# A change to a kernel

A Trainium2 kernel in raw Bass. Each change is traced through the code before it is run; then its result is given, and at the end why.

## The inputs

From the reference program:

~~~python
kernel_name = 'mk_cond_resid_d4_seqx_r2_c4d35f'
~~~

The reference program's inputs, by name, type and shape:

~~~text
x: float32 [16, 512, 512]
cond_1024: float32 [16, 512]
L0_cond_W1: float32 [512, 512]
L0_cond_b1: float32 [512]
L0_cond_W2: float32 [512, 512]
L0_cond_b2: float32 [512]
L1_cond_Wx: float32 [512, 512]
L1_cond_Wh: float32 [512, 512]
L1_cond_b: float32 [512]
L2_cond_W_f: float32 [512, 512]
L2_cond_b_f: float32 [512]
L2_cond_W_i: float32 [512, 512]
L2_cond_b_i: float32 [512]
L2_cond_W_h: float32 [512, 512]
L2_cond_b_h: float32 [512]
L3_cond_base_layer: float32 [512, 512]
L3_cond_w1: float32 [512, 512]
L3_cond_b1: float32 [512]
L3_cond_w2: float32 [512, 8192]
L3_cond_b2: float32 [8192]
L3_cond_ln_g: float32 [512]
L3_cond_ln_b: float32 [512]
~~~

## The kernel

This version passes the check below. Parts that the changes do not touch are left out, as marked.

~~~python
from contextlib import ExitStack
import concourse.bass as bass
from concourse import mybir
P = 128
B, T, D = 16, 512, 512
C = D // P
TS = 32
NBLK = T // TS
TOK = B * TS
RANK = 8
PADB = 32
EPS2 = 1e-8
LN_EPS = 1e-5
PIECES = 8
PW = TOK // PIECES
STAGE = 8
F32, F32R, F16, I32 = mybir.dt.float32, mybir.dt.float32r, mybir.dt.float16, mybir.dt.int32
# ... lines 18 to 23 left out
LAST_GROUPS = [("f", 0), ("i", 0), ("c", 0), ("f", 1), ("i", 1), ("c", 1), ("f", 2), ("i", 2), ("f", 3), ("i", 3), ("c", 2), ("c", 3)]
# ... lines 25 to 31 left out
DVE_LATE = {0: [("r", 3, 7)], 1: [("n", 2)], 3: [("n", 3)], 12: [("x1", 0)], 13: [("s", 0)], 14: [("r", 0, 1), ("r", 0, 2)],
            15: [("r", 0, 4), ("r", 0, 5)], 16: [("x1", 1), ("r", 0, 7)], 17: [("s", 1)], 18: [("r", 1, 1), ("r", 1, 2)],
            19: [("r", 1, 4), ("r", 1, 5)], 20: [("x1", 2), ("r", 1, 7)], 21: [("n", 0)], 23: [("s", 2)],
            24: [("x1", 3), ("r", 2, 1)], 25: [("r", 2, 3), ("r", 2, 4)], 26: [("r", 2, 6), ("r", 2, 7)], 27: [("n", 1)], 29: [("s", 3)],
# ... lines 36 to 39 left out
ACT_FIRST = {t: [("w", t - 1)] for t in range(1, W_PIECES + 1)}
for _step, _work in ((2, ("x1h1", 0)), (3, ("x1h1", 1)), (4, ("x1h1", 2)), (5, ("x1h1", 3)), (7, ("mv", 0)), (8, ("mv", 1)), (9, ("mv", 2)),
                     (10, ("mv", 3)), (15, ("x", 0)), (19, ("x", 1)), (23, ("x", 2)), (27, ("x", 3)), (27, ("x1h", 0)), (28, ("x1h", 1)),
                     (29, ("x1h", 2)), (30, ("x1h", 3))):
# ... lines 44 to 50 stand in the diff
    with ExitStack() as keep:
        def sb(name, shape, dt=F32):
            return keep.enter_context(nc.sbuf_tensor(name, shape, dt))
        ident = sb("ident", [P, P])
# ... lines 55 to 58 left out
        xnat = sb("xnat", [P, C, D])
        xnew = sb("xnew", [P, C, TOK])
        xt0 = sb("xt0", [P, C, TOK])
        xw = [sb(f"xw{q}", [P, TS, C, B]) for q in range(2)]
        hbuf = sb("hbuf", [P, TS, C, B])
        wx_hi, wx_lo = sb("wx_hi", [P, C, D], F32R), sb("wx_lo", [P, C, D], F32R)
        gin, nin, xin, braw = [xnew[:], by_chunk(xw[0])], [by_chunk(hbuf), by_chunk(xw[1])], [xt0[:], xnat[:]], xnat[:]
# ... lines 66 to 71 left out
def recurrence(nc, v):
    x, ident, condT = v["x"], v["ident"], v["condT"]
    x2_d, g_d, n_d, xa_d, xb_d = (v[k] for k in "x2_d g_d n_d xa_d xb_d".split())
    xnat, xnew, xw, hbuf, gin, nin, xin, braw, bhi, blo = (v[k] for k in "xnat xnew xw hbuf gin nin xin braw bhi blo".split())
    with ExitStack() as ctx:
# ... lines 77 to 85 left out
        whs = sb("whs", [P, 4])
# ... lines 87 to 93 left out
        x1hi, x1lo = sb("x1hi", [P, C, TOK], F32R), sb("x1lo", [P, C, TOK], F32R)
        with ExitStack() as early:
            stage = [early.enter_context(nc.sbuf_tensor(f"stage{e}", [P, C, D], F32)) for e in range(2)]
# ... lines 97 to 100 left out
        fbuf, ibuf, rbuf = gates[:, 0:2], gates[:, 2:4], gates[:, 4:6]
        gst, nst = gn[:, 0:2], gn[:, 2:4]
        warm = sb("warm", [P, 1])
        bank = [ps(f"bank{i}", [P, TOK]) for i in range(4)]
        trb = [ps(f"trb{i}", [P, TOK]) for i in range(2)]
# ... lines 106 to 113 stand in the diff
            return view.rearrange("p c d -> p (c d)")
        raw = {"1": by_chunk(hbuf), "2": by_chunk(xw[1]), "f": stage[0][:], "i": stage[1][:],
               "c": gates[:, 0:C]}
        wT1, wT2, wx, wh, w1h = xt[1][:], gn[:], xt[0][:], gates[:, 0:C], by_chunk(xw[1])
        ring = [flat(stage[0][:]), flat(stage[1][:]), flat(gates[:, 0:C])]
        c2s = gn
        lr = [rbuf[:, e, :].rearrange("p (r d) -> p r d", r=RANK) for e in range(2)]
        crow, cent, ae = sb("crow", [B, D]), sb("cent", [B, D]), sb("ae", [B, D])
        lng, lnb = sb("lng", [B, D]), sb("lnb", [B, D])
        row = sb("row", [1, 3, D])
        ones = sb("ones", [1, PADB])
        stat = sb("stat", [B, 4])
        aeT = sb("aeT", [P, C, PADB])
        sg, hg, zs = (sb(s, [P, P]) for s in ("sg", "hg", "zs"))
        hT, hgT = sb("hT", [P, C, PADB]), sb("hgT", [P, C, PADB])
        (d_cond, d_w1, d_w2, d_wx, d_wh, d_f, d_i, d_c, d_rows, d_ln, d_h1, d_bias, d_c2) = (
            sem("p_" + s) for s in "d_cond d_w1 d_w2 d_wx d_wh d_f d_i d_c d_rows d_ln d_h1 d_bias d_c2".split())
        d_ring, d_lr = [sem(f"p_d_ring{e}") for e in range(3)], [sem(f"p_d_lr{e}") for e in range(2)]
        (s_id, s_one, s_pad, s_cols, s_colsT, s_wt, s_w1T, s_w1Tv, s_w2T, s_w2Tv, s_z, s_zc, s_v, s_sg, s_turn, s_turned, s_ln, s_ae,
         s_mx, s_amx, s_wh, s_wxh, s_wxl, s_wt3, s_w3h, s_w3l, s_hyp, s_lr) = (
            sem("p_" + s) for s in ("s_id s_one s_pad s_cols s_colsT s_wt s_w1T s_w1Tv s_w2T s_w2Tv s_z s_zc s_v s_sg s_turn s_turned s_ln s_ae "
                                    "s_mx s_amx s_wh s_wxh s_wxl s_wt3 s_w3h s_w3l s_hyp s_lr").split())
        d_x2, d_last = v["d_x2"], v["d_last"]
        d_x, d_early, d_base = (sem("r_" + s) for s in "d_x d_early d_base".split())
        s_b2, s_bh, s_lowd = (sem("r_" + s) for s in "s_b2 s_bh s_lowd".split())
        d_g, d_n = ([sem(f"r_d_{s}{e}") for e in range(2)] for s in "gn")
        (s_tr, s_x1, s_x1h, s_x1l, s_mv, s_xp, s_xw, s_rec, s_pre0, s_pre, s_h, s_hs, s_x2, s_x2h, s_x2l, s_f, s_i, s_c, s_fs, s_is,
         s_gs, s_r, s_fr, s_in, s_g, s_n, s_h0) = (
            sem("r_" + s) for s in ("s_tr s_x1 s_x1h s_x1l s_mv s_xp s_xw s_rec s_pre0 s_pre s_h s_hs s_x2 s_x2h s_x2l s_f s_i s_c s_fs s_is "
                                    "s_gs s_r s_fr s_in s_g s_n s_h0").split())
        UP = C
        def cnt(j, per, pos):
            i, q = j
            return i * (2 * per) + (q * per + pos)
        def nxt(j):
            return (j[0], 1) if j[1] == 0 else (j[0] + 1, 0)
        def prv(j):
            return (j[0], 0) if j[1] == 1 else (j[0] - 1, 1)
        FIRST, LAST = (0, 0), (NBLK // 2 - 1, 1)
        def first(j, n=0):
            return isinstance(j[0], int) and 2 * j[0] + j[1] == n
        block = ctx.enter_context(nc.Block())
# ... lines 156 to 163 stand in the diff
            def spill_x2(b):
                sp.wait_ge(s_x2, cnt(b, C, C))
                for m in range(C):
                    spill(x2_d, xt[b[1]][:, m, :], b, m, d_x2)
# ... lines 168 to 172 left out
            def middle(j, ahead):
                for m in range(2):
                    spill_gn(prv(j), m)
# ... lines 176 to 178 left out
            def head(j):
                spill_x2(prv(j))
                for m in range(2, C):
                    spill_gn(prv(prv(j)), m)
            def weight(dst, src, done):
                sp.dma_start(dst, src.rearrange("(c p) d -> p c d", p=P)).then_inc(done, 16)
            def as_row(src):
                return src.rearrange("(a d) -> a d", a=1)
# ... lines 187 to 193 left out
            def factors_out(g):
                sp.wait_ge(s_lr, g + 1)
                for e in range(C):
                    src, d0 = lr[g % 2][e * PADB:e * PADB + B], (g % 2 * C + e) * (D // RANK)
                    if g < 2:
                        sp.dma_start(xa_d[:, :, d0:d0 + D // RANK].rearrange("r b d -> b r d"), src).then_inc(d_lr[g % 2], 16)
                    else:
                        for copy in range(2):
# ... lines 202 to 213 stand in the diff
            sp.wait_ge(s_wt, 2 * C)
            weight(w1h, v["w1"], d_h1)
            weight(raw["f"], v["Wf"], d_f)
            weight(raw["i"], v["Wi"], d_i)
            sp.wait_ge(s_tr, C)
            load_x(TS)
            sp.wait_ge(s_wh, 8)
            sp.wait_ge(s_z, 3)
            weight(raw["c"], v["Wc"], d_c)
            for k, w in (("f", "bf"), ("i", "bi"), ("c", "bc")):
                sp.dma_start(bias[k][:], v[w].rearrange("(c p) -> p c", p=P), allow_slow_non_contiguous=True).then_inc(d_bias, 16)
            for g in range(C):
                for e in range(C):
                    q = g * C + e
                    sp.dma_start(c2s[e * PADB:(e + 1) * PADB, g, :],
                                 as_row(v["c2"][q * D:(q + 1) * D]).to_broadcast([PADB, D])).then_inc(d_c2, 16)
            sp.wait_ge(s_tr, C * 2)
            load_x(2 * TS)
# ... lines 232 to 239 left out
            with sp.Fori(0, NBLK // 2 - 2) as i:
                for j, ahead in (((i, 1), 4), ((i + 1, 0), 5)):
                    middle(j, i * (2 * TS) + ahead * TS)
                    head(nxt(j))
            i = NBLK // 2 - 2
# ... lines 245 to 247 left out
            head(LAST)
            middle(LAST, None)
            sp.wait_ge(d_x2, 16 * C * (NBLK - 1))
            spill_x2(LAST)
            weight(braw, v["base"], d_base)
            for m in range(2, C):
                spill_gn(prv(LAST), m)
            for e in range(2):
                sp.wait_ge(d_g[e], 16 * (C // 2 * (NBLK - 1) + 1))
                sp.wait_ge(d_n[e], 16 * (C // 2 * (NBLK - 1) + 1))
            early = T - TS
            for b, dst, src in ((0, gin, g_d), (0, nin, n_d), (0, xin, x2_d), (1, gin, g_d), (1, nin, n_d)):
                sp.dma_start(dst[b][:, :, 0:early], src[b, :, :, 0:early]).then_inc(d_early, 16)
            for m in range(C):
                sp.wait_ge(s_g, cnt(LAST, C, UP + m + 1))
# ... lines 263 to 269 stand in the diff
        @block.tensor
# ... lines 271 to 277 stand in the diff
                if a == C - 1:
                    done.then_inc(s_tr, 1)
            def step(j, t):
                pe.wait_ge(s_hs, cnt(j, TS, t + 1))
# ... lines 282 to 292 left out
            def bank_free(j, n, prep):
                b = prv(j) if not first(j) else None
                kind, m = GROUPS[n - 4]
                if n < 4:
                    if first(j):
                        pe.wait_ge(s_w3l, 2 * C + n + 1)
                    elif first(j, 1) and n < 2:
# ... lines 300 to 314 left out
            def group_part(n, lo, hi, p, b):
                kind, m = GROUPS[n]
                if lo == 0:
                    if kind == "x":
                        pe.wait_ge(s_x1h, cnt(p, C, C))
                        pe.wait_ge(s_x1l, cnt(p, C, C))
# ... lines 321 to 324 left out
                for e in range(lo, hi):
                    last = nc.tensor.matmul(bank[n % 4][:], mms[e][0], mms[e][1], start=(e == 0), stop=(e == GM - 1))
                if hi == GM:
                    last.then_inc({"x": s_xp, "f": s_f, "i": s_i, "c": s_c}[kind], 1)
            def weight_piece(n):
# ... lines 330 to 333 left out
                    pe.wait_ge(s_xw, C)
                else:
                    pe.wait_ge(s_w3l, n - C + 1)
                turn_weight(raw[k], n % C, bank[n % 4], s_wt3)
# ... lines 338 to 343 stand in the diff
                    pe.wait_ge(s_lr, g - 1)
                for e in range(C):
                    last = nc.tensor.matmul(lrp[g][e * PADB:(e + 1) * PADB, :], hgT[:, k, :], ring[u % 3][:, e * D:(e + 1) * D],
                                            start=(k == 0), stop=(k == C - 1), tile_position=(0, e * PADB))
                last.then_inc(s_hyp, 1)
            def first_block():
# ... lines 350 to 355 stand in the diff
                    if t < W_PIECES:
                        weight_piece(t)
                    if TR_STEP <= t < TR_STEP + C * C:
                        transpose((1, 0), (t - TR_STEP) // C, (t - TR_STEP) % C)
                    if t >= X_STEP and at < C * GM:
                        n, begin = at // GM, at % GM
                        if begin == 0:
                            bank_free(FIRST, n, True)
# ... lines 364 to 367 left out
            def steps(j, lo, hi, l2=True, prep=True):
                b = prv(j) if not first(j) else None
# ... lines 370 to 382 left out
            def rows_to_cols(src, n):
                if n:
                    pe.wait_ge(s_colsT, n)
                for c in range(C):
                    last = nc.tensor.transpose(cols[:, c, :], src[:, c * P:(c + 1) * P], ident[0:B, 0:B])
                last.then_inc(s_cols, 1)
            def turn_weight(src, c, dst, done):
                for r in range(C):
                    last = nc.tensor.transpose(dst[:, r * P:(r + 1) * P], src[:, r, c * P:(c + 1) * P], ident[:])
                last.then_inc(done, 1)
            def dense(lhs, w, n, z=z):
                for c in range(C):
                    for e in range(C):
                        last = nc.tensor.matmul(z[e * PADB:(e + 1) * PADB, :], lhs[:, c, :], w[:, c, e * P:(e + 1) * P],
                                                start=(c == 0), stop=(c == C - 1 and n is None), tile_position=(0, e * PADB))
                for e in range(C if n is not None else 0):
                    last = nc.tensor.matmul(z[e * PADB:(e + 1) * PADB, :], ones[:], row[:, n, e * P:(e + 1) * P],
                                            start=False, stop=True, tile_position=(0, e * PADB))
                last.then_inc(s_z, 1)
            def turn(src):
                nc.tensor.transpose(turned, src[:], ident[:]).then_inc(s_turn, 1)
            pe.wait_ge(s_id, 2)
            pe.wait_ge(d_cond, 16)
            rows_to_cols(crow, 0)
# ... lines 407 to 415 stand in the diff
            pe.wait_ge(s_one, 1)
            dense(condT, wT1, 0)
            pe.wait_ge(d_w2, 16)
            for c in range(C):
                turn_weight(raw["2"], c, bank[c], s_wt)
            pe.wait_ge(s_v, 1)
            turn(hg)
            pe.wait_ge(s_turned, 1)
# ... lines 424 to 435 stand in the diff
            pe.wait_ge(s_wxl, C)
            for k in range(C):
                pe.wait_ge(s_x1h, k + 1)
                for m in range(C):
# ... lines 440 to 445 stand in the diff
            dense(aeT, w1h, 2, z3)
            pe.wait_ge(s_x1l, C)
            for m in range(C):
                for k in range(C):
                    last = nc.tensor.matmul(bank[m][:], split["x"][0][:, k, m * P:(m + 1) * P], x1lo[:, k, :], start=False, stop=(k == C - 1))
                last.then_inc(s_xp, 1)
                if m == 1:
                    pe.wait_ge(s_zc, 1)
# ... lines 454 to 463 stand in the diff
                for j in ((i, 1), (i + 1, 0)):
                    steps(j, HEAD, TS)
                    steps(nxt(j), 0, HEAD)
            steps(LAST, HEAD, TS, prep=False)
            for n, (kind, m) in enumerate(LAST_GROUPS):
                if n < C:
                    left_by_pass(n, LAST)
                else:
                    before, chunk = LAST_GROUPS[n - C]
                    pe.wait_ge({"f": s_fs, "i": s_is, "c": s_n}[before], cnt(LAST, C, UP + chunk + 1))
                for e in range(2 * C):
                    if n == 0 and e % 2 == 0:
                        pe.wait_ge(s_x2h, cnt(LAST, C, e // 2 + 1))
                    nc.tensor.matmul(bank[n % 4][:], split[kind][e % 2][:, e // 2, m * P:(m + 1) * P], x2hi[:, e // 2, :], start=(e == 0), stop=False)
                if n == 0:
                    pe.wait_ge(s_x2l, cnt(LAST, C, C // 2))
                    pe.wait_ge(s_lowd, C // 2)
                for k in range(C):
                    last = nc.tensor.matmul(bank[n % 4][:], split[kind][0][:, k, m * P:(m + 1) * P], x2lo[:, k, :], start=False, stop=(k == C - 1))
                last.then_inc({"f": s_f, "i": s_i, "c": s_c}[kind], 1)
        @block.scalar
        def _(act):
            unscale = act.alloc_register("unscale")
            def sigmoid_table():
                nc.scalar.activation(warm[:], ident[:, 0:1], ACT.Sigmoid)
            def tanh(j, t):
                act.wait_ge(s_pre, cnt(j, TS, t + 1))
                if t % STAGE == 0 and not first(j):
                    act.wait_ge(s_x2, cnt(prv(j), C, t // STAGE + 1))
                nc.scalar.activation(hs[:, :, 0, :], pre[:], ACT.Tanh, scale=unscale).then_inc(s_h, 1)
                nc.scalar.activation(hbuf[:, t], pre[:], ACT.Tanh, scale=unscale).then_inc(s_h, 1)
            def x1_high(p, m):
                act.wait_ge(s_x1, cnt(p, C, m + 1))
                if not first(p):
                    act.wait_ge(s_xp, cnt(prv(p), C, C))
                nc.scalar.copy(x1hi[:, m, :], xnew[:, m, :]).then_inc(s_x1h, 1)
            def move(p, m):
# ... lines 501 to 503 left out
                act.wait_ge(s_x1, cnt(p, C, m + 1))
                nc.scalar.copy(xt[p[1]][:, m, :], xnew[:, m, :]).then_inc(s_mv, 1)
# ... lines 506 to 509 left out
            def input_products(p, m):
                act.wait_ge(s_xp, cnt(p, C, m + 1))
                nc.scalar.activation(xw[p[1]][:, :, m, :].rearrange("p t b -> p b t"), bank[m][:].rearrange("p (b t) -> p b t", t=TS),
                                     ACT.Identity, bias=sbx[:, m:m + 1], scale=whs[:, 2:3]).then_inc(s_xw, 1)
            def gate(b, kind, m, n=None):
# ... lines 515 to 518 left out
                nc.scalar.activation(buf[:, m % 2, :], bank[n % 4][:], ACT.Sigmoid, bias=bias[kind][:, m:m + 1]).then_inc(done, 1)
# ... lines 520 to 527 left out
            def weight_high(n):
                act.wait_ge(s_wt3, n + 1)
                nc.scalar.copy(split["fic"[n // C]][0][:, n % C, :], bank[n % 4][:]).then_inc(s_w3h, 1)
# ... lines 531 to 544 left out
            def steps(j, lo, hi, l2=True, prep=True):
                b = prv(j) if not first(j) else None
                for t in range(lo, hi):
                    tanh(j, t)
                    for kind, m in ACT_WORK.get(t, []):
# ... lines 550 to 559 left out
                        elif kind == "g" and t < HEAD and l2 and not first(j):
                            forget_share(prv(b), m)
                        elif kind == "g" and t >= HEAD and l2:
                            forget_share(b, m)
            act.wait_ge(s_ln, 2)
            nc.scalar.activation(ae[:], cent[:], ACT.Square, accum_out=stat[:, 1:2]).then_inc(s_ln, 1)
            act.wait_ge(s_ln, 4)
            nc.scalar.activation(stat[:, 3:4], stat[:, 2:3], ACT.Sqrt).then_inc(s_ln, 1)
            for c in (0, 2):
                act.wait_ge(s_wt, c + 1)
                nc.scalar.copy(wT1[:, c, :], bank[c][:]).then_inc(s_w1T, 1)
            act.wait_ge(s_z, 1)
            nc.scalar.activation(sg[:], z, ACT.Sigmoid).then_inc(s_sg, 1)
            for c in (0, 2):
                act.wait_ge(s_wt, C + c + 1)
                nc.scalar.copy(wT2[:, c, :], bank[c][:]).then_inc(s_w2T, 1)
            act.wait_ge(d_wx, 16)
            for c in range(C):
                nc.scalar.copy(split["x"][0][:, c, :], wx[:, c, :]).then_inc(s_wxh, 1)
            act.wait_ge(s_z, 2)
            act.wait_ge(s_v, 1)
            nc.scalar.activation(sg[:], z, ACT.Sigmoid).then_inc(s_sg, 1)
            for m in range(C):
                x1_high(FIRST, m)
            act.wait_ge(s_wxl, C)
            for m in range(C):
                move(FIRST, m)
            act.wait_ge(s_z, 4)
            act.wait_ge(s_turned, 1)
            nc.scalar.activation(hg[:], z3, ACT.Gelu).then_inc(s_sg, 1)
            sigmoid_table()
            act.wait_ge(s_wh, 8)
            act.reg_load(unscale, whs[0:1, 3:4].bitcast(I32))
            for m in range(C):
                input_products(FIRST, m)
            act.wait_ge(d_bias, 64)
            first_block()
            steps((0, 1), 0, HEAD, l2=False)
            with act.Fori(0, NBLK // 2 - 1) as i:
                sigmoid_table()
                for j in ((i, 1), (i + 1, 0)):
                    steps(j, HEAD, TS)
                    steps(nxt(j), 0, HEAD)
            sigmoid_table()
            steps(LAST, HEAD, TS, prep=False)
            for m in range(C):
                x2_high(LAST, m)
            forget_share(prv(LAST), C - 1)
            for kind, m in LAST_GROUPS[:-2]:
                if kind != "c":
                    gate(LAST, kind, m, LAST_GROUPS.index((kind, m)))
                if kind == "i" and m:
                    forget_share(LAST, m - 1)
# ... lines 613 to 616 left out
            forget_share(LAST, C - 1)
            act.wait_ge(d_early, 80)
            act.wait_ge(s_g, UP + C * NBLK)
            for b in range(2):
                nc.scalar.copy(gin[b][:, :, T - TS:], g_last[:, :, b * TS:(b + 1) * TS])
        @block.gpsimd
        def _(pool):
            def x1_low(p, m):
                pool.wait_ge(s_x1h, cnt(p, C, m + 1))
                nc.gpsimd.tensor_tensor(x1lo[:, m, :], xnew[:, m, :], x1hi[:, m, :].bitcast(F32), ALU.subtract).then_inc(s_x1l, 1)
            def x2_low(b, m):
                pool.wait_ge(s_x2h, cnt(b, C, m + 1))
                nc.gpsimd.tensor_tensor(x2lo[:, m, :], xt[b[1]][:, m, :], x2hi[:, m, :].bitcast(F32), ALU.subtract).then_inc(s_x2l, 1)
            def add_h(j, s):
                pool.wait_ge(s_h, cnt(j, 2 * TS, 2 * STAGE * (s + 1)))
                if s == 0:
                    pool.wait_ge(s_mv, cnt(j, C, C))
                xs = xt[j[1]][:].rearrange("p c (b t) -> p c b t", t=TS)[:, :, :, s * STAGE:(s + 1) * STAGE]
                nc.gpsimd.tensor_tensor(xs, xs, hbuf[:, s * STAGE:(s + 1) * STAGE].rearrange("p t c b -> p c b t"), ALU.add).then_inc(s_x2, 1)
# ... lines 636 to 641 stand in the diff
            def head(j, l2=True):
                b = prv(j)
                if l2:
                    shares(prv(b), C - 1)
                for m in range(C):
                    x2_low(b, m)
            def middle(j, l2=True, prep=True):
                p = nxt(nxt(j))
                b = prv(j) if not first(j) else None
# ... lines 651 to 654 left out
                if l2:
                    shares(b, 0)
                if prep:
                    x1_low(p, 1)
                if l2:
                    shares(b, 1)
# ... lines 661 to 665 left out
                if l2:
                    shares(b, 2)
                add_h(j, 3)
            nc.gpsimd.memset(ident[:], 0.0).then_inc(s_id, 1)
            nc.gpsimd.memset(ones[:], 1.0).then_inc(s_one, 1)
            pool.wait_ge(s_id, 1)
            nc.gpsimd.affine_select(out=ident[:], in_=ident[:], compare_op=ALU.not_equal, fill=1.0, base=0,
                                    pattern=[[-1, P]], channel_multiplier=1).then_inc(s_id, 1)
# ... lines 674 to 680 stand in the diff
            for m in range(C):
                x1_low((0, 1), m)
            middle(FIRST, l2=False)
            head((0, 1), l2=False)
            with pool.Fori(0, NBLK // 2 - 1) as i:
# ... lines 686 to 688 left out
            middle(LAST, prep=False)
            for m in range(C // 2):
                x2_low(LAST, m)
            shares(prv(LAST), C - 1)
            for m in range(C - 1):
# ... lines 694 to 707 stand in the diff
                dve.wait_ge(s_fs, cnt(b, C, UP + m + 1))
                dve.wait_ge(s_is, cnt(b, C, UP + m + 1))
                dve.wait_ge(s_in, cnt(b, C, UP + m - 1))
                dve.wait_ge(s_fr, cnt(b, C, UP + m - 1))
                nc.vector.scalar_tensor_tensor(rbuf[:, m % 2, :], fbuf[:, m % 2, :], EPS2, ibuf[:, m % 2, :], ALU.add, ALU.add).then_inc(s_gs, 1)
            def recip(b, m, e, n=1):
                if e == 0:
                    dve.wait_ge(s_gs, cnt(b, C, m + 1))
                piece = rbuf[:, m % 2, e * PW:(e + n) * PW]
                nc.vector.reciprocal(piece, piece).then_inc(s_r, n)
            def new_info(b, m, n=None):
                n = GROUPS.index(("c", m)) if n is None else n
                dve.wait_ge(s_c, cnt(b, C, UP + m + 1))
                dve.wait_ge(s_in, cnt(b, C, UP + m + 1))
                if first(b, NBLK - 1):
                    dst = n_last[:, m, :]
                else:
                    dve.wait_ge(d_n[m % 2], cnt(b, 16 * C // 2, 16 * (m // 2) + 16))
                    dst = nst[:, m % 2, :]
                nc.vector.scalar_tensor_tensor(dst, bank[n % 4][:], bias["c"][:, m:m + 1], ibuf[:, m % 2, :],
                                               ALU.add, ALU.mult).then_inc(s_n, 1)
            def work(j, t, item, l2, prep):
                kind, m = item[0], item[1]
# ... lines 731 to 733 left out
                elif l2 and (t >= HEAD or not first(j)):
# ... lines 735 to 737 left out
                    elif kind == "r":
                        recip(b, m, item[2])
                    else:
                        new_info(b, m)
            def weight_low(n):
                dve.wait_ge(s_w3h, n + 1)
                nc.vector.tensor_tensor(split["fic"[n // C]][1][:, n % C, :], bank[n % 4][:], split["fic"[n // C]][0][:, n % C, :].bitcast(F32),
                                        ALU.subtract).then_inc(s_w3l, 1)
            def factors(g):
# ... lines 747 to 750 left out
                nc.vector.tensor_tensor(lr[g % 2], lrp[g][:].rearrange("p (d r) -> p r d", r=RANK),
                                        c2s[:, g, :].rearrange("p (d r) -> p r d", r=RANK), ALU.add).then_inc(s_lr, 1)
            def first_work(item):
                if item[0] == "w":
                    weight_low(item[1])
                elif item[0] == "x11":
                    x1_gated((0, 1), item[1])
                elif item[0] == "x1":
# ... lines 759 to 764 stand in the diff
            def steps(j, lo, hi, l2=True, prep=True, early=DVE_EARLY, late=DVE_LATE, work=work):
                for t in range(lo, hi):
                    if t == 0:
                        dve.wait_ge(s_xw, cnt(j, C, C))
                    dve.wait_ge(s_rec, cnt(j, TS, t + 1))
                    nc.vector.tensor_tensor(pre0[:], rec[:, :, 0, :], xw[j[1]][:, t], ALU.add).then_inc(s_pre0, 1)
                    dve.wait_ge(s_pre0, cnt(j, TS, t + 1))
                    nc.vector.tensor_tensor(pre[:], rec[:, :, 1, :], pre0[:], ALU.add).then_inc(s_pre, 1)
                    for item in early.get(t, []):
                        work(j, t, item, l2, prep)
                    dve.wait_ge(s_h, cnt(j, 2 * TS, 2 * t + 2))
                    nc.vector.tensor_tensor(hs[:, :, 1, :], hbuf[:, t], hs[:, :, 0, :], ALU.subtract).then_inc(s_hs, 1)
                    for item in late.get(t, []):
                        work(j, t, item, l2, prep)
            nc.vector.memset(condT[:], 0.0).then_inc(s_pad, 1)
            nc.vector.memset(aeT[:], 0.0).then_inc(s_pad, 1)
            nc.vector.memset(hs[:], 0.0).then_inc(s_hs, 1)
            for n, s in enumerate((s_c, s_fs, s_is, s_fr, s_in, s_g, s_n)):
                nc.vector.memset(pre0[:, 0, n:n + 1], 0.0).then_inc(s, UP)
            for n, s in enumerate(d_g + d_n):
                nc.vector.memset(pre0[:, 1, n:n + 1], 0.0).then_inc(s, 16)
            dve.wait_ge(d_cond, 16)
            nc.vector.tensor_reduce(stat[:, 0:1], crow[:], axis=AX.X, op=ALU.add).then_inc(s_ln, 1)
            dve.wait_ge(s_ln, 1)
            nc.vector.scalar_tensor_tensor(cent[:], stat[:, 0:1].to_broadcast([B, D]), -1.0 / D, crow[:], ALU.mult, ALU.add).then_inc(s_ln, 1)
            dve.wait_ge(s_cols, 1)
            dve.wait_ge(s_pad, 2)
            nc.vector.tensor_copy(condT[:, :, 0:B], cols).then_inc(s_colsT, 1)
            dve.wait_ge(s_ln, 3)
# ... lines 794 to 809 stand in the diff
            nc.vector.tensor_copy(hT[:].rearrange("p c b -> p (c b)"), turned).then_inc(s_turned, 1)
# ... lines 811 to 824 stand in the diff
            nc.vector.tensor_scalar(whs[:, 0:1], whs[:, 2:3], 2.0 ** -100, 2.0 ** 120, ALU.max, ALU.min).then_inc(s_wh, 1)
            dve.wait_ge(s_wh, 2)
            nc.vector.tensor_scalar(whs[:, 3:4], whs[:, 0:1], 2.0 ** -14, None, ALU.mult).then_inc(s_wh, 1)
            nc.vector.tensor_scalar(whs[:, 1:2].bitcast(I32), whs[:, 0:1].bitcast(I32), -1, 254 << 23, ALU.mult, ALU.add).then_inc(s_wh, 1)
            dve.wait_ge(s_wh, 4)
            nc.vector.tensor_scalar(whs[:, 2:3], whs[:, 1:2], 2.0 ** 14, None, ALU.mult).then_inc(s_wh, 1)
            dve.wait_ge(s_wh, 5)
            nc.vector.tensor_scalar(wh_hi[:], wh, whs[:, 2:3], None, ALU.mult).then_inc(s_wh, 1)
            dve.wait_ge(s_wh, 6)
            nc.vector.scalar_tensor_tensor(wh_lo[:], wh, whs[:, 2:3], wh_hi[:], ALU.mult, ALU.subtract).then_inc(s_wh, 1)
            dve.wait_ge(s_z, 3)
            nc.vector.tensor_copy(zs[:], z).then_inc(s_zc, 1)
            dve.wait_ge(d_bias, 16)
# ... lines 838 to 845 stand in the diff
            dve.wait_ge(s_h0, 1)
            steps(FIRST, 0, TS, early=DVE_FIRST_EARLY, late=DVE_FIRST_LATE, work=lambda j, t, item, l2, prep: first_work(item))
            steps((0, 1), 0, HEAD, early={}, late=DVE_SECOND_LATE, work=lambda j, t, item, l2, prep: first_work(item))
            with dve.Fori(0, NBLK // 2 - 1) as i:
                for j in ((i, 1), (i + 1, 0)):
                    steps(j, HEAD, TS)
                    steps(nxt(j), 0, HEAD)
            steps(LAST, HEAD, TS, prep=False)
            for m in range(C // 2, C):
                dve.wait_ge(s_x2h, cnt(LAST, C, m + 1))
                nc.vector.tensor_tensor(x2lo[:, m, :], xt[1][:, m, :], x2hi[:, m, :].bitcast(F32), ALU.subtract).then_inc(s_lowd, 1)
            for t in range(HEAD):
                for item in DVE_EARLY.get(t, []) + DVE_LATE.get(t, []):
                    work(nxt(LAST), t, item, True, False)
            dve.wait_ge(d_base, 16)
            for c in range(C):
                at = slice(c * P, (c + 1) * P)
                nc.vector.scalar_tensor_tensor(braw[:, c, at], ident[:], 2.0, braw[:, c, at], ALU.mult, ALU.add).then_inc(s_b2, 1)
            for m in range(C):
                gate_sum(LAST, m)
                recip(LAST, m, 0, PIECES)
                if m == 0:
# ... lines 868 to 876 stand in the diff
                nc.vector.tensor_copy(nin[b][:, :, T - TS:], n_last[:, :, b * TS:(b + 1) * TS])
def tail(nc, v):
    condT, out, ident = v["condT"], v["out"], v["ident"]
    gin, nin, xin, bhi, blo = (v[k] for k in "gin nin xin bhi blo".split())
    x2_d, g_d, n_d, xa_d, xb_d, d_x2, d_last = (v[k] for k in "x2_d g_d n_d xa_d xb_d d_x2 d_last".split())
    with ExitStack() as ctx:
# ... lines 883 to 911 left out
        d_g, d_n, d_x, d_xb = ([sem(f"t_d_{s}{q}") for q in range(2)] for s in ("g", "n", "x", "xb"))
# ... lines 913 to 917 left out
        def cnt(b, per, pos):
            i, q = b
            return i * (2 * per) + (q * per + pos)
# ... lines 921 to 928 left out
        def _(sp):
            streams = ((gin, g_d, d_g), (nin, n_d, d_n), (xin, x2_d, d_x))
            def load(q, b):
                for dst, src, done in streams:
                    sp.dma_start(dst[q], src[bass.ds(b, 1)].rearrange("a p c t -> (a p) c t")).then_inc(done[q], 16)
            def load_factor(q, b):
                for g in range(3):
                    sp.dma_start(grp(xbr[q], g), xb_d[bass.ds(b, 1), :, :].rearrange("a r d -> (a r) d")).then_inc(d_xb[q], 16)
# ... lines 937 to 944 left out
            def store(b):
                for t in range(NT):
                    sp.wait_ge(s_o, cnt(b, NT, NT + t + 1))
                    sp.dma_start(out[bass.ds(number(b), 1), t * P:(t + 1) * P, :].rearrange("a p d -> (a p) d"), oout[:, t, :]).then_inc(d_out[t], 16)
            sp.dma_start(xar[:], xa_d.rearrange("r b d -> (r b) d")).then_inc(d_xa, 16)
            sp.wait_ge(d_x2, 16 * C * NBLK)
            sp.dma_start(xin[1], x2_d[1]).then_inc(d_x[1], 16)
# ... lines 952 to 968 left out
        def _(dve):
            def scans(b, m, first=False):
# ... lines 971 to 975 left out
                nc.vector.tensor_tensor_scan(Sb[:, m % 2, ::-1], gin[q][:, m, ::-1], zero[:], 1.0, ALU.mult, ALU.add).then_inc(s_S, 1)
                if m >= 2 or not first:
                    dve.wait_ge(s_xp, cnt(b, C, m - 1))
                nc.vector.tensor_tensor_scan(Pb[:, m % 2, :], gin[q][:, m, :], zero[:], condT[:, m, bass.ds(number(b), 1)],
                                             ALU.mult, ALU.add).then_inc(s_P, 1)
            def sum_u(b, m):
                dve.wait_ge(s_u, cnt(b, C, m + 1))
                nc.vector.tensor_tensor_scan(U[b[1]][:, m, :], one[:], U[b[1]][:, m, :], 0.0, ALU.mult, ALU.add).then_inc(s_H, 1)
            def add_sum(b, m):
                dve.wait_ge(s_xp, cnt(b, C, m + 1))
                dve.wait_ge(s_H, cnt(b, C, m + 1))
                nc.vector.tensor_tensor(X[b[1]][:, m, :], X[b[1]][:, m, :], U[b[1]][:, m, :], ALU.add).then_inc(s_x3, 1)
            def x3_low(b, m):
                dve.wait_ge(s_x3h, cnt(b, C, m + 1))
                nc.vector.tensor_tensor(x3lo[b[1]][:, m, :], X[b[1]][:, m, :], x3hi[b[1]][:, m, :].bitcast(F32), ALU.subtract).then_inc(s_lowd, 1)
            def factor_low(b):
                dve.wait_ge(s_xbh, cnt(b, 1, 1))
                nc.vector.tensor_tensor(grp(xbs[b[1]], 1), grp(xbr[b[1]], 1), grp(xbs[b[1]], 1).bitcast(F32), ALU.subtract).then_inc(s_xbl, 1)
            def y_low(b):
                dve.wait_ge(s_yh, cnt(b, 1, 1))
                nc.vector.tensor_tensor(grp(ys[b[1]], 2), grp(yp[b[1]], 2), grp(ys[b[1]], 2).bitcast(F32), ALU.subtract).then_inc(s_yl, 1)
# ... lines 997 to 1013 left out
            for m in range(C):
                scans((0, 0), m, True)
                dve.wait_ge(s_P, m + 1)
                dve.wait_ge(d_x[0], 16)
                nc.vector.tensor_tensor(X[0][:, m, :], xin[0][:, m, :], Pb[:, m % 2, :], ALU.add).then_inc(s_xp, 1)
            dve.wait_ge(s_xah, 1)
            nc.vector.tensor_tensor(xa[:, :, :, RANK:PAIR], xat[:].rearrange("p c r b -> p c b r"),
                                    xa[:, :, :, 0:RANK].bitcast(F32), ALU.subtract).then_inc(s_xal, 1)
# ... lines 1022 to 1030 left out
        def _(pool):
            def times_n(b, m):
# ... lines 1033 to 1036 left out
                nc.gpsimd.tensor_tensor(U[q][:, m, :], nin[q][:, m, :], Sb[:, m % 2, :], ALU.mult).then_inc(s_u, 1)
            def add_P(b, m):
                q = b[1]
                if m == 0:
                    pool.wait_ge(d_x[q], b[0] * 16 + 16)
                pool.wait_ge(s_P, cnt(b, C, m + 1))
                nc.gpsimd.tensor_tensor(X[q][:, m, :], xin[q][:, m, :], Pb[:, m % 2, :], ALU.add).then_inc(s_xp, 1)
            def x3_low(b, m):
                pool.wait_ge(s_x3h, cnt(b, C, m + 1))
                nc.gpsimd.tensor_tensor(x3lo[b[1]][:, m, :], X[b[1]][:, m, :], x3hi[b[1]][:, m, :].bitcast(F32), ALU.subtract).then_inc(s_lowp, 1)
# ... lines 1047 to 1071 left out
        def _(act):
# ... lines 1073 to 1080 left out
            def factor_groups(b):
                nc.scalar.copy(xag[b[1]][:].rearrange("p c (g r) -> p c g r", r=GRP)[:, :, :, 0:PAIR],
                               xa[:, :, bass.ds(number(b), 1), :].to_broadcast([P, C, 3, PAIR])).then_inc(s_xag, 1)
# ... lines 1084 to 1168 left out
~~~

## The check

Each version is built for the chip and then run in the instruction-level simulator with its race detector on. The run must end, and the outputs must be finite and agree with the reference within bounds. A version can fail by a data race, a semaphore race, a deadlock, NaN or inf, wrong values, a read of memory that it has not written, or a refusal by the build. The simulator fills memory that was never written with NaN and refuses most reads of bytes that still belong to an earlier tile.

## Change 1, to the kernel above

~~~diff
--- before.py
+++ after.py
@@ -44,7 +44,7 @@
     ACT_FIRST.setdefault(_step, []).append(_work)
 DVE_FIRST_EARLY = {m + 1: [("x11", m)] for m in range(C)}
 DVE_FIRST_LATE = {t: [("w", t - 2)] for t in range(2, W_PIECES + 2)}
-for _step, _work in ((12, ("x1", 0)), (16, ("l", 0)), (17, ("x1", 1)), (20, ("x1", 2)), (21, ("l", 1)), (24, ("x1", 3)), (26, ("l", 2)), (31, ("l", 3))):
+for _step, _work in ((3, ("hgT",)), (12, ("x1", 0)), (16, ("l", 0)), (17, ("x1", 1)), (20, ("x1", 2)), (21, ("l", 1)), (24, ("x1", 3)), (26, ("l", 2)), (31, ("l", 3))):
     DVE_FIRST_LATE.setdefault(_step, []).append(_work)
 DVE_SECOND_LATE = {3: [("lout",)]}
 def build(nc, x, cond, W1, b1, W2, b2, Wx, Wh, bx, Wf, bf, Wi, bi, Wc, bc, base, w1, c1, w2, c2, ln_g, ln_b, out):
@@ -106,8 +106,8 @@
         recb, aux = ps("recb", [P, TOK]), ps("aux", [P, TOK])
         rec = recb[:, 0:C * 2 * B].rearrange("p (c a b) -> p c a b", c=C, a=2)
         turned = recb[:, 2 * P:3 * P]
+        lrp = [aux, bank[0], aux, bank[1]]
         z3 = trb[0][:, 0:P]
-        lrp = [aux, bank[0], aux, bank[1]]
         z = aux[:, 0:P]
         cols = aux[:, P:P + C * B].rearrange("p (c b) -> p c b", c=C)
         def flat(view):
@@ -156,8 +156,8 @@
         @block.sync
         def _(sp):
             def load_x(t0):
-                for b in range(B):
-                    sp.dma_start(xnat[b % 4 * TS:(b % 4 + 1) * TS, b // 4, :], x[b, bass.ds(t0, TS), :]).then_inc(d_x, 16)
+                for a in range(C):
+                    sp.dma_start(xnat[:, a, :], x[a * P // TS:(a + 1) * P // TS, bass.ds(t0, TS), :]).then_inc(d_x, 16)
             def spill(dst, src, b, m, done):
                 sp.dma_start(dst[:, :, m, bass.ds(b[0] * (2 * TS) + b[1] * TS, TS)].rearrange("b p t -> p b t"),
                              src.rearrange("p (b t) -> p b t", t=TS)).then_inc(done, 16)
@@ -202,12 +202,12 @@
                             sp.dma_start(xb_d[:, copy * RANK:(copy + 1) * RANK, d0:d0 + D // RANK], src).then_inc(d_lr[g % 2], 16)
             sp.dma_start(crow[:], v["cond"]).then_inc(d_cond, 16)
             weight(raw["1"], v["W1"], d_w1)
+            weight(raw["2"], v["W2"], d_w2)
+            for n, k in enumerate(("b1", "b2", "c1")):
+                sp.dma_start(row[:, n, :], as_row(v[k])).then_inc(d_rows, 16)
+            weight(wx, v["Wx"], d_wx)
             for dst, k in ((lng, "ln_g"), (lnb, "ln_b")):
                 sp.dma_start(dst[:], as_row(v[k]).to_broadcast([B, D])).then_inc(d_ln, 16)
-            for n, k in enumerate(("b1", "b2", "c1")):
-                sp.dma_start(row[:, n, :], as_row(v[k])).then_inc(d_rows, 16)
-            weight(raw["2"], v["W2"], d_w2)
-            weight(wx, v["Wx"], d_wx)
             load_x(0)
             weight(wh, v["Wh"], d_wh)
             sp.dma_start(sbx[:], v["bx"].rearrange("(c p) -> p c", p=P), allow_slow_non_contiguous=True).then_inc(d_bias, 16)
@@ -263,7 +263,7 @@
                 spill(g_d, g_last[:, m, :], LAST, m, d_last)
                 sp.wait_ge(s_n, cnt(LAST, C, UP + m + 1))
                 spill(n_d, n_last[:, m, :], LAST, m, d_last)
-            sp.wait_ge(d_x, 16 * B * (NBLK + 1))
+            sp.wait_ge(d_x, 16 * C * (NBLK + 1))
             for e in range(2):
                 sp.wait_ge(d_lr[e], 16 * C * 3)
             sp.wait_ge(d_bias, 64)
@@ -271,7 +271,7 @@
         def _(pe):
             def transpose(p, m, a):
                 if m == 0 and a == 0:
-                    pe.wait_ge(d_x, cnt(p, 16 * B, 16 * B))
+                    pe.wait_ge(d_x, cnt(p, 16 * C, 16 * C))
                 if a == 0 and (m >= 2 or not first(p)):
                     pe.wait_ge(s_x1, cnt(p, C, m - 1))
                 done = nc.tensor.transpose(trb[m % 2][:, a * P:(a + 1) * P], xnat[:, a, m * P:(m + 1) * P], ident[:])
@@ -338,6 +338,8 @@
             def factor_piece(u):
                 g, k = u // C, u % C
                 pe.wait_ge(d_ring[u % 3], 16 * (u // 3 + 1))
+                if u == 0:
+                    pe.wait_ge(s_turned, 4)
                 if k == 0 and g % 2:
                     pe.wait_ge(s_xw, C + g // 2 + 1)
                 elif k == 0 and g:
@@ -350,6 +352,9 @@
                 at = 0
                 for t in range(TS):
                     step(FIRST, t)
+                    if t == 1:
+                        pe.wait_ge(s_sg, 3)
+                        nc.tensor.transpose(z, hg[:], ident[:]).then_inc(s_turn, 1)
                     if t < C:
                         for a in range(C):
                             transpose((0, 1), t, a)
@@ -407,9 +412,7 @@
             pe.wait_ge(d_w1, 16)
             for c in range(C):
                 turn_weight(raw["1"], c, bank[c], s_wt)
-            pe.wait_ge(s_ae, 1)
-            rows_to_cols(ae, 1)
-            pe.wait_ge(s_colsT, 2)
+            pe.wait_ge(s_colsT, 1)
             pe.wait_ge(s_w1T, 2)
             pe.wait_ge(s_w1Tv, 2)
             pe.wait_ge(d_rows, 48)
@@ -424,12 +427,11 @@
             pe.wait_ge(s_w2T, 2)
             pe.wait_ge(s_w2Tv, 2)
             dense(hT, wT2, 1)
-            for m in range(2):
-                for a in range(C):
-                    transpose(FIRST, m, a)
             pe.wait_ge(s_sg, 2)
             turn(sg)
-            for m in range(2, C):
+            pe.wait_ge(s_ae, 1)
+            rows_to_cols(ae, 1)
+            for m in range(C):
                 for a in range(C):
                     transpose(FIRST, m, a)
             pe.wait_ge(s_wxh, C)
@@ -440,6 +442,7 @@
                     for e, w in enumerate(split["x"]):
                         nc.tensor.matmul(bank[m][:], w[:, k, m * P:(m + 1) * P], x1hi[:, k, :], start=(k == 0 and e == 0), stop=False)
             pe.wait_ge(d_wh, 16)
+            pe.wait_ge(s_colsT, 2)
             dense(condT, wh, None)
             pe.wait_ge(d_h1, 16)
             pe.wait_ge(s_x1, C)
@@ -454,10 +457,8 @@
                     pe.wait_ge(s_turned, 2)
                     turn(zs)
             pe.wait_ge(s_sg, 3)
+            pe.wait_ge(s_wh, 8)
             pe.wait_ge(s_turned, 3)
-            turn(hg)
-            pe.wait_ge(s_wh, 8)
-            pe.wait_ge(s_turned, 4)
             first_block()
             steps((0, 1), 0, HEAD)
             with pe.Fori(0, NBLK // 2 - 1) as i:
@@ -636,6 +637,9 @@
             def shares(b, m):
                 pool.wait_ge(s_r, cnt(b, C * PIECES, PIECES * (m + 1)))
                 nc.gpsimd.tensor_tensor(ibuf[:, m % 2, :], ibuf[:, m % 2, :], rbuf[:, m % 2, :], ALU.mult).then_inc(s_in, 1)
+                forget_part(b, m)
+            def forget_part(b, m):
+                pool.wait_ge(s_r, cnt(b, C * PIECES, PIECES * (m + 1)))
                 nc.gpsimd.tensor_tensor(fbuf[:, m % 2, :], fbuf[:, m % 2, :], rbuf[:, m % 2, :], ALU.mult).then_inc(s_fr, 1)
             def first_end(dst, src, b):
                 nc.gpsimd.tensor_copy(dst[:, :, T - TS:], src[:, :, b * TS:(b + 1) * TS])
@@ -674,7 +678,7 @@
             for c in range(C):
                 pool.wait_ge(s_wxh, c + 1)
                 nc.gpsimd.tensor_tensor(split["x"][1][:, c, :], wx[:, c, :], split["x"][0][:, c, :].bitcast(F32), ALU.subtract).then_inc(s_wxl, 1)
-            for m in range(C):
+            for m in range(2):
                 x1_low(FIRST, m)
             pool.wait_ge(s_mx, 1)
             nc.gpsimd.partition_all_reduce(whs[:, 1:2], whs[:, 0:1], P, bass.bass_isa.ReduceOp.max).then_inc(s_amx, 1)
@@ -694,14 +698,14 @@
                 shares(LAST, m)
             pool.wait_ge(d_early, 80)
             first_end(xin[0], xt[1], 0)
-            shares(LAST, C - 1)
+            forget_part(LAST, C - 1)
         @block.vector
         def _(dve):
             def x1_gated(p, m):
                 dve.wait_ge(s_tr, cnt(p, C, m + 1))
                 if not first(p):
                     dve.wait_ge(s_mv, cnt(prv(p), C, m + 1))
-                    dve.wait_ge(s_x1l, cnt(prv(p), C, m + 1))
+                    dve.wait_ge(s_x1l, cnt(prv(p), C, C if first(p, 1) else m + 1))
                 nc.vector.tensor_tensor(xnew[:, m, :].rearrange("p (b t) -> p b t", t=TS), trb[m % 2][:].rearrange("p (b t) -> p b t", t=TS),
                                         gate2[:, m, :].unsqueeze(2).to_broadcast([P, B, TS]), ALU.mult).then_inc(s_x1, 1)
             def gate_sum(b, m):
@@ -759,6 +763,9 @@
                     x1_gated((1, 0), item[1])
                 elif item[0] == "l":
                     factors(item[1])
+                elif item[0] == "hgT":
+                    dve.wait_ge(s_turn, 4)
+                    nc.vector.tensor_copy(hgT[:].rearrange("p c b -> p (c b)"), z).then_inc(s_turned, 1)
                 else:
                     for e in range(2):
                         dve.wait_ge(d_lr[e], 16 * C * 3)
@@ -794,16 +801,9 @@
             nc.vector.tensor_scalar(stat[:, 2:3], stat[:, 1:2], 1.0 / D, LN_EPS, ALU.mult, ALU.add).then_inc(s_ln, 1)
             dve.wait_ge(s_ln, 5)
             nc.vector.reciprocal(stat[:, 0:1], stat[:, 3:4]).then_inc(s_ln, 1)
-            dve.wait_ge(s_ln, 6)
-            dve.wait_ge(d_ln, 32)
-            nc.vector.scalar_tensor_tensor(cent[:], cent[:], stat[:, 0:1], lng[:], ALU.mult, ALU.mult).then_inc(s_ln, 1)
-            dve.wait_ge(s_ln, 7)
-            nc.vector.tensor_tensor(ae[:], cent[:], lnb[:], ALU.add).then_inc(s_ae, 1)
             for c in (1, 3):
                 dve.wait_ge(s_wt, c + 1)
                 nc.vector.tensor_copy(wT1[:, c, :], bank[c][:]).then_inc(s_w1Tv, 1)
-            dve.wait_ge(s_cols, 2)
-            nc.vector.tensor_copy(aeT[:, :, 0:B], cols).then_inc(s_colsT, 1)
             dve.wait_ge(s_sg, 1)
             nc.vector.tensor_tensor(hg[:], z, sg[:], ALU.mult).then_inc(s_v, 1)
             dve.wait_ge(s_turn, 1)
@@ -811,14 +811,24 @@
             for c in (1, 3):
                 dve.wait_ge(s_wt, C + c + 1)
                 nc.vector.tensor_copy(wT2[:, c, :], bank[c][:]).then_inc(s_w2Tv, 1)
+            dve.wait_ge(s_ln, 6)
+            dve.wait_ge(d_ln, 32)
+            nc.vector.scalar_tensor_tensor(cent[:], cent[:], stat[:, 0:1], lng[:], ALU.mult, ALU.mult).then_inc(s_ln, 1)
+            dve.wait_ge(s_ln, 7)
+            nc.vector.tensor_tensor(ae[:], cent[:], lnb[:], ALU.add).then_inc(s_ae, 1)
             dve.wait_ge(s_turn, 2)
             by_batch = turned.rearrange("p (c b) -> p c b", c=C)[:, :, 0:B]
             nc.vector.tensor_scalar(gate2[:], by_batch, 2.0, None, ALU.add).then_inc(s_turned, 1)
+            dve.wait_ge(s_cols, 2)
+            nc.vector.tensor_copy(aeT[:, :, 0:B], cols).then_inc(s_colsT, 1)
             dve.wait_ge(s_turned, 2)
             for m in range(C):
                 x1_gated(FIRST, m)
             dve.wait_ge(d_wh, 16)
             nc.vector.tensor_reduce(whs[:, 0:1], wh, axis=AX.XY, op=ALU.max, apply_absolute_value=True).then_inc(s_mx, 1)
+            for m in range(2, C):
+                dve.wait_ge(s_x1h, m + 1)
+                nc.vector.tensor_tensor(x1lo[:, m, :], xnew[:, m, :], x1hi[:, m, :].bitcast(F32), ALU.subtract).then_inc(s_x1l, 1)
             dve.wait_ge(s_amx, 1)
             nc.vector.tensor_scalar(whs[:, 2:3].bitcast(I32), whs[:, 1:2].bitcast(I32), 0x7F800000, None, ALU.bitwise_and).then_inc(s_wh, 1)
             dve.wait_ge(s_wh, 1)
@@ -838,8 +848,6 @@
             nc.vector.tensor_scalar(sbx[:], sbx[:], whs[:, 2:3], None, ALU.mult).then_inc(s_wh, 1)
             dve.wait_ge(s_turn, 3)
             nc.vector.tensor_scalar(h0wh[:], by_batch, whs[:, 2:3], None, ALU.mult).then_inc(s_turned, 1)
-            dve.wait_ge(s_turn, 4)
-            nc.vector.tensor_copy(hgT[:].rearrange("p c b -> p (c b)"), turned).then_inc(s_turned, 1)
             dve.wait_ge(s_xw, C)
             dve.wait_ge(s_turned, 3)
             nc.vector.tensor_tensor(xw[0][:, 0], xw[0][:, 0], h0wh[:], ALU.add).then_inc(s_h0, 1)
@@ -868,9 +876,12 @@
                     for c in range(C):
                         dve.wait_ge(s_bh, c + 1)
                         nc.vector.tensor_tensor(blo[:, c, :], braw[:, c, :], bhi[:, c, :].bitcast(F32), ALU.subtract)
-                if m < 2 or m == C - 1:
-                    for c in ((m,) if m < 2 else (2, 3)):
-                        new_info(LAST, c, LAST_GROUPS.index(("c", c)))
+                if m < 2:
+                    new_info(LAST, m, LAST_GROUPS.index(("c", m)))
+            new_info(LAST, C - 2, LAST_GROUPS.index(("c", C - 2)))
+            dve.wait_ge(s_r, C * PIECES * NBLK)
+            nc.vector.tensor_tensor(ibuf[:, 1, :], ibuf[:, 1, :], rbuf[:, 1, :], ALU.mult).then_inc(s_in, 1)
+            new_info(LAST, C - 1, LAST_GROUPS.index(("c", C - 1)))
             dve.wait_ge(d_early, 80)
             dve.wait_ge(s_n, UP + C * NBLK)
             for b in range(2):
~~~

### Trace

1. Hunks in diff order:
- `DVE_FIRST_LATE` gains `("hgT",)` at step 3.
- `lrp` moves up one line.
- `load_x` becomes 4 DMAs instead of 16, on `d_x`.
- SP load order changes: W2, rows and Wx now precede ln.
- The final `d_x` wait and the PE `transpose` wait scale by C.
- `factor_piece` waits `s_turned` 4.
- `first_block` transposes `hg` into `z` (aux) at t == 1.
- PE preamble: the `ae` turn moves after `turn(sg)`, FIRST transposes follow it, and `s_colsT` 2 is awaited before `dense(condT, wh, None)`. `turn(hg)` goes.
- Pool: `shares` is split, `x1_low(FIRST)` covers m 0..1, and the last share becomes `forget_part`.
- DVE: the `s_x1l` wait changes, an hgT branch is added, the ln/ae block and aeT copy move, x1lo 2..3 is added, and the end block changes.

2. `load_x`: `x[a * P // TS:(a + 1) * P // TS, bass.ds(t0, TS), :]` gives batches 0..3 for a=0 and 12..15 for a=3. Partition order is 32·(b%4)+t, chunk b//4, as the old loop wrote. The source is [4,32,512] and the destination [128,512]: 65536 elements each, the same row-major order, but different ranks. Does the builder accept that? The batch stride (512·512) and time stride (512) cannot merge, so the source keeps three dims. Every other printed DMA has matching shapes, and the Trainium skill does not say whether unequal ranks are refused. This remains an open risk, with no printed line against it.

3. `d_x` counts: FIRST needs `cnt((0,0),64,64)` = 64, (0,1) needs 128, (1,0) needs 192; each load adds 4·16 = 64. The last wait is 64·17 against the old 256·17, so the number of loads is unchanged. Loads are separated by `s_tr` waits (C, then 2C), so full counts mean landed data. The DMA page of the Trainium skill says only the full multiple of 16 shows that, and these waits ask for it.

4. Moving `ae`. PE's first `dense(condT, wT1, 0)` now needs `s_colsT` 1, which the condT copy increments, so condT is ready and aux is free. Later, PE waits `s_sg` 2, so ACT's read of `z` is over; DVE's read ended at `s_v` 1. Then `rows_to_cols(ae, 1)` writes aux. DVE reads `cols` after `s_cols` 2, and PE's next aux write, `dense(condT, wh, None)`, sits behind `s_colsT` 2. The PSUM page of the Trainium skill forbids two engines in one bank and quadrant at once; each handover here has a wait.

5. Could the new order deadlock? DVE: wT2 copies, ae (`s_ae`), wait `s_turn` 2, gate2, wait `s_cols` 2, aeT, `x1_gated`. PE: `dense(hT, wT2, 1)`, wait `s_sg` 2, turn(sg), wait `s_ae`, rows_to_cols, FIRST transposes. DVE's `s_ae` precedes its `s_turn` 2 wait, and depends only on `s_ln` 6 and `d_ln`, whose loads no wait blocks. Transpose m=2 waits `s_x1` 1, from `x1_gated(FIRST, 0)`, which needs `s_tr` 1. No cycle.

6. `recb`: gate2 reads `turned` after `s_turn` 2, and PE rewrites it in `turn(zs)` after `s_turned` 2. h0wh gives `s_turned` 3, awaited by PE before `first_block` writes `rec`. Closed.

7. The hg transpose. ACT's Gelu reads `z3` in trb[0] and increments `s_sg` to 3; PE still waits for that before `first_block`, so transposes of (0,1) cannot overwrite z3. At t == 1 PE writes `z` in aux. Its last reader was the zs copy, and PE passed `s_zc` 1 before `turn(zs)`. `s_turn` goes 1 (hg), 2 (sg), 3 (zs), 4 (new). DVE's branch waits 4, and copies [128,128] into hgT's 4·32 columns.

8. Does `s_turned` 4 reach `factor_piece(0)` without a cycle? DVE copies at late step 3, after `s_rec` for t=3. So the piece must follow PE step 3. Its call lies in omitted lines 364 to 367 or nearby. `ring[0]` is stage[0], which holds raw f until `weight_piece` 0..3 read it at t = 0..3, so ring data useful to a piece cannot exist before then. DVE's copy also follows its `s_hs` increment for step 3, and `("w", 1)` before it depends on piece 1 only. lrp[0] is aux as well, and the new wait puts the matmul after DVE's read.

9. x1lo halves. Pool does 0 and 1, DVE does 2 and 3 after `s_x1h` m+1; both increment `s_x1l`. Question: can PE's `s_x1l` >= 4 be met by other increments? Only four exist for FIRST. Pool's (0,1) pieces need `s_x1h` beyond 4, hence `x1_gated((0,1))`, which now waits `C if first(p, 1)`, that is 4. Thus the fifth increment follows all four. For (1,0), m=0 the target is 5, and block (0,1) comes from Pool alone. There is no partial-count ambiguity.

10. xnew reuse: DVE overwrites xnew[m] for (0,1) after `s_x1l` 4, so both subtract engines are done, and after `s_mv` m+1 for ACT. x1lo on DVE has two SBUF inputs at partition 0 and the form already used for x2lo. Pool's wait on `s_mx` is fed by the reduce that precedes DVE's x1lo, so the scale chain proceeds.

11. End block. Pool runs `shares(LAST, 0..2)`, then `forget_part(LAST, 3)` for fbuf. DVE runs `new_info(LAST, 2)`, waiting `s_in` = 4+60+3 = 67, all Pool's. It then waits `s_r` = 4·8·16 = 512 and multiplies ibuf[:,1], making 68; `new_info(LAST, 3)` waits 68. DVE's increment is therefore after Pool's 67th, and no wait sees mixed early counts.

12. ibuf[:,1] was written by gate i,3, awaited as `s_is` in `gate_sum(LAST, 3)`. rbuf[:,1] comes from DVE's own reciprocal and `s_r` 512 covers completion. Pool only reads rbuf and writes fbuf concurrently, so bytes are disjoint. `s_fr` still gets its fourth count, so `forget_share(LAST, C - 1)` has its source. PE's c,2 and c,3 groups wait on f,2 and i,2 sigmoids, not on the moved DVE work.

13. Remaining edits: `lrp` uses names already defined; SP's reordered loads have no waits and their own semaphores; the `("hgT",)` branch never indexes item[1].

14. Weighing: all new semaphore totals agree and each bank handover has a wait. The riskiest new access is the aux transpose of hg, closed by `s_zc` before it and `s_turned` 4 after it. The residual doubt is the unequal ranks in `load_x` and the unseen call site of `factor_piece`. The forecast is that the version passes.

Verdict before the run: it passes the check (chance of passing: 77 in 100).

### Result

The version passed the check.

## Why change 1 passed

A near version failed with a data race:

~~~text
PsumBankConflict: PSUM bank conflict (core 0): PE WRITE(trb0) and the earlier Activation READ(trb0) both use PSUM bank 4, partitions 0-31, and nothing orders them: the earlier instruction is Activation instruction #25 and engine PE is only synchronized with Activation instructions through #16.
Prior Instruction I-6287 : ACT Activation wait:S[p_s_turned]>=1 out=[dt.float32@hg_set:[[128, 128], [1, 128]]] in=[dt.float32@trb0_set:[[512, 128], [1, 128]], 0, 1, 0] func=ActivationFunctionType.Gelu  update:S[p_s_sg]++1
[cut]
~~~

From that version to this one (the hunks that bear on the fault; 6 others are left out):

~~~diff
--- before.py
+++ after.py
@@ -451,10 +457,5 @@
                     pe.wait_ge(s_turned, 2)
                     turn(zs)
-            pe.wait_ge(s_ae, 1)
-            rows_to_cols(ae, 1)
-            pe.wait_ge(s_colsT, 2)
-            pe.wait_ge(d_h1, 16)
-            pe.wait_ge(s_x1, C)
-            dense(aeT, w1h, 2, z3)
+            pe.wait_ge(s_sg, 3)
             pe.wait_ge(s_wh, 8)
             pe.wait_ge(s_turned, 3)
@@ -585,12 +586,12 @@
             for m in range(C):
                 move(FIRST, m)
-            act.wait_ge(s_wh, 8)
-            act.reg_load(unscale, whs[0:1, 3:4].bitcast(I32))
-            for m in range(C):
-                input_products(FIRST, m)
             act.wait_ge(s_z, 4)
             act.wait_ge(s_turned, 1)
             nc.scalar.activation(hg[:], z3, ACT.Gelu).then_inc(s_sg, 1)
             sigmoid_table()
+            act.wait_ge(s_wh, 8)
+            act.reg_load(unscale, whs[0:1, 3:4].bitcast(I32))
+            for m in range(C):
+                input_products(FIRST, m)
             act.wait_ge(d_bias, 64)
             first_block()
~~~

The place most likely to break is `z3 = trb[0][:, 0:P]`. The scalar engine's Gelu reads it, and `first_block` soon makes PE overwrite trb[0]: at t = 0 the branch `if t < C` runs `transpose((0, 1), t, a)` into `trb[m % 2]`.

The change moves the hg transpose out of the preamble, where `pe.wait_ge(s_sg, 3)` used to guard it. That wait stays before `first_block()` and, as in the kernel before the change, keeps PE off trb[0]. The Gelu is the third `s_sg` increment, after two sigmoids.

The near version has no such wait there. Its only `s_sg` 3 wait is the one at t == 1, after the t = 0 transposes. Its message names the Gelu's READ(trb0), with PE synchronized only through Activation #16. Counting the scalar instructions in the near order, #25 is the Gelu, after four `input_products`, and #16 is the last `x1_high`. The PE write is likely the t = 0 transpose; the message prints no PE instruction.

The rule comes from the message and the PSUM page: two engines in one bank and quadrant need an order. In the version that passed, the Gelu also moved ahead of `input_products`; the wait is what orders the pair.

On a chip. No chip run of this version is shown, and a pass in the simulator leaves that open.

The trace in hindsight. Step 7 decided it: PE waits `s_sg` 3 before `first_block`, the line the near version lacks.

Step 5, "depends only on `s_ln` 6 and `d_ln`", is false: `ae` also waits `s_ln` 7 and queues behind the wT2 copies, which wait up to `s_wt` 8.

Step 8, "depends on piece 1 only", is false: `weight_low(1)` waits `s_w3h` 2, so pieces 0 and 1.

Step 11, "all Pool's", is false: of 67, four come from DVE's memset and 63 from Pool.

The pass settles step 2's doubt about unequal ranks. Step 8's call site of `factor_piece` rested on left-out lines; the run shows no race or hang there.

To carry over. When a PE transpose moves later and the wait that guarded it could move with it, check which other PSUM reader that same wait holds off, here the Gelu on `z3` in trb[0], before the next write to that bank.
